# A change to a kernel

A Trainium2 kernel in raw Bass. Each change is traced through the code before it is run; then its result is given, and at the end why.

## The inputs

The reference program's inputs, by name, type and shape:

~~~text
x: float32 [256, 512]
src: int32 [4352]
dst: int32 [4352]
edge_weight: float32 [4352]
L0_gnn_W: float32 [512, 512]
L0_gnn_b: float32 [512]
L0_mix_W_qkv: float32 [512, 1536]
L0_mix_random_matrix: float32 [64, 32]
L0_mix_W_out: float32 [512, 512]
L0_mix_b_out: float32 [512]
L0_ffn_Wg: float32 [512, 8]
L0_ffn_bg: float32 [8]
L0_ffn_W1: float32 [8, 512, 64]
L0_ffn_b1: float32 [8, 64]
L0_ffn_W2: float32 [8, 64, 512]
L0_ffn_b2: float32 [8, 512]
L1_gnn_weight: float32 [512, 512]
L1_gnn_bias: float32 [512]
L1_mix_w_qkv: float32 [1536, 512]
L1_mix_b_qkv: float32 [1536]
L1_mix_w_proj: float32 [512, 512]
L1_mix_b_proj: float32 [512]
L1_mix_w_feat: float32 [256, 512]
L1_ffn_ln1_g: float32 [512]
L1_ffn_ln1_b: float32 [512]
L1_ffn_Wr: float32 [512, 64]
L1_ffn_codebook: float32 [64, 64]
L1_ffn_W1: float32 [64, 512, 64]
L1_ffn_b1: float32 [64, 64]
L1_ffn_W2: float32 [64, 64, 512]
L1_ffn_b2: float32 [64, 512]
L1_ffn_Ws1: float32 [512, 1024]
L1_ffn_bs1: float32 [1024]
L1_ffn_Ws2: float32 [1024, 512]
L1_ffn_bs2: float32 [512]
L1_ffn_ffln_g: float32 [512]
L1_ffn_ffln_b: float32 [512]
L1_ffn_Wf1: float32 [512, 64]
L1_ffn_bf1: float32 [64]
L1_ffn_Wf2: float32 [64, 512]
L1_ffn_bf2: float32 [512]
~~~

## The kernel

This version passes the check below. Parts that the changes do not touch are left out, as marked.

~~~python
from contextlib import ExitStack
import numpy as np
import concourse.bass as bass
from concourse import mybir
ALU = mybir.AluOpType
ACT = mybir.ActivationFunctionType
F32 = mybir.dt.float32
F32R = mybir.dt.float32r
F16 = mybir.dt.float16
I32 = mybir.dt.int32
U32 = mybir.dt.uint32
P = 128
T = 256
D = 512
NT = T // P
KT = D // P
EDGES = 4352
ET = EDGES // P
# ... lines 19 to 25 left out
SHARED_GROUPS = 2
GROUPS = SHARED_GROUPS + E1 * DFF // D
UNITS = P * DFF // D
LN_EPS = 1e-5
NORM_EPS = 1e-6
DENOM_EPS = 1e-8
TEMP = 0.7
SHARED_SCALE = 0.25
LO_SCALE = 4096.0
VW = D // 2 + 2
ZW = D // 2 + HEADS // 2
HOTS = 8
# ... lines 38 to 44 stand in the diff
V0, GNN0, OUT0, UP0, DOWN0, GNN1, K1, Q1, V1, PROJ1, FFN1 = range(11)
STATIC_AT = K1
def ffn1_blocks():
    order = [("up", 0)]
    for g in range(GROUPS):
        if g + 1 < GROUPS:
            order.append(("up", g + 1))
        order.append(("down", g))
    return order
FFN1_ORDER = ffn1_blocks()
BLOCKS = FFN1 + len(FFN1_ORDER)
STEADY = FFN1_ORDER.index(("up", SHARED_GROUPS))
# ... lines 57 to 61 left out
def raw_index(i):
    return UNSPLIT + i + (1 if i >= STATIC_AT else 0)
RAW_STATIC = UNSPLIT + STATIC_AT
N_RAW = UNSPLIT + BLOCKS + 1
COL_B1_0, COL_LN_G, COL_LN_B, COL_FF_G, COL_FF_B, COL_BK, COL_BQ, COL_B1 = 0, 4, 8, 12, 16, 20, 24, 28
COL_BF1 = COL_B1 + 4 * GROUPS
COLS = COL_BF1 + 1
SM_R, SM_WG = 0, HD
SMALL = HD + KT * E0
ST_FEAT, ST_RF = 0, KT * M1
STATIC = ST_RF + KT * P
ROW_GNN1, ROW_PROJ1 = 0, 1
# ... lines 74 to 80 stand in the diff
SERIES = {
    "bn": LN, "mv": LN, "var": LN, "rstd": LN, "xn": NORMS,
    "turned": NORMS, "hi": CUTS, "lo": CUTS,
    "f": (("q", 1), ("k", 1), ("kv", 2), ("k1", 4), ("q1", 4), ("v1", 2)),
    "done": (("fold", 4), ("q", 1), ("k", 1), ("v", 2), ("g_a", 1), ("kv", 1), ("g_b", 1), ("z", 2),
             ("agg0", 2), ("o", 2),
             ("lg0", 1), ("s", 2), ("k1", 2), ("q1", 2), ("v1", 2), ("ksum1", 1),
             ("kv1", 2), ("p1", 2), ("r", 1), ("lg1", 1)),
}
def series(name):
    stage, _, what = name.rpartition("_")
    before = 0
    for other, times in SERIES.get(what, ()):
        if other == stage:
            return f"all_{what}", before
        before += times
    return name, 0
def nth(name, n):
    return series(name)[1] + n
def last_use(i):
    if i < FFN1:
        return (("v_done", 2), ("g_b_done", 1), ("o_done", 2), ("ffn0_up", 2),
# ... lines 103 to 109 stand in the diff
        sems = {}
        def sem(name):
            name = series(name)[0]
            if name not in sems:
                sems[name] = ctx.enter_context(nc.semaphore(name))
            return sems[name]
        bank = [ctx.enter_context(nc.psum_tensor(f"bank{i}", [P, 512], F32)) for i in range(8)]
        raw = sb("raw", [P, RAWS, 2048])
        w_hi = [sb(f"w_hi{i}", [P, 2048], F32R) for i in range(SLOTS)]
        w_lo = [sb(f"w_lo{i}", [P, 2048], F32R) for i in range(SLOTS)]
        st_hi = sb("static_hi", [P, STATIC], F32R)
        st_lo = sb("static_lo", [P, STATIC], F32R)
# ... lines 122 to 126 left out
        v_hi = sb("v_hi", [P, NT * 2 * VW], F32R)
        v_lo = sb("v_lo", [P, NT * 2 * VW], F32R)
        pr_hi = sb("proj_hi", [P, 1024], F32R)
        pr_lo = sb("proj_lo", [P, 1024], F32R)
        wide_hi = sb("wide_hi", [P, 2048], F32R)
        wide_lo = sb("wide_lo", [P, 2048], F32R)
# ... lines 133 to 136 left out
        fa = sb("fa", [P, 1024])
        fb = sb("fb", [P, 1024])
        adj_hi = sb("adj_hi", [P, 2, 512], F32R)
        adj_lo = sb("adj_lo", [P, 2, 512], F32R)
        sel = sb("sel", [P, (GROUPS - SHARED_GROUPS) * P], F16)
        rows = sb("rows", [P, 3, D])
        colsb = sb("colsb", [P, COLS])
        smr = sb("small_raw", [P, SMALL])
        b2s = sb("b2s", [E1 + 1, D])
        wf2s = sb("wf2s", [P, D])
        cbs = sb("cbs", [64, E1])
        bgs = sb("bgs", [P, E0])
# ... lines 149 to 157 stand in the diff
        ones32 = sb("ones32", [P, 2])
        pcol = sb("pcol", [P, 4])
        mhalf = sb("mhalf", [P, 2])
        warm = sb("warm", [P, 2])
        st = sb("bnst", [P, NT, 6])
        mv = sb("mv", [P, NT, 2])
        ve = sb("ve", [P, NT])
        rstd = sb("rstd", [P, NT])
        ve2 = sb("ve2", [P, NT])
        rstd2 = sb("rstd2", [P, NT])
        nrm = sb("nrm", [P, 2, 8])
        rden = sb("rden", [P, 2, 8])
# ... lines 170 to 181 left out
        deg = sb("deg", [P, NT])
# ... lines 183 to 188 left out
        hots = (adj_hi[:, :, :].rearrange("p a b -> p (a b)"), adj_lo[:, :, :].rearrange("p a b -> p (a b)"),
                st_hi[:, 0:4 * T], st_lo[:, 0:4 * T], w_hi[spare][:, 0:4 * T], w_hi[spare][:, 4 * T:8 * T],
                w_lo[spare][:, 0:4 * T], w_lo[spare][:, 4 * T:8 * T])
        assert len(hots) == HOTS and spare == UP0
        def flat(t):
            return t[:, :, :].rearrange("p a b -> p (a b)")
        def f32(ap):
            return ap.bitcast(F32)
        def tile_of(t, tt):
            return t[:, 0:KT * T].rearrange("p (k t) -> p k t", k=KT)[:, :, tt * P:(tt + 1) * P]
        def tile_of_bank(b):
            return bank[b][:, :].rearrange("p (k t) -> p k t", k=KT)
        def values(t, tt, at=0, to=D // 2):
            return t[:, 2 * tt * VW:2 * (tt + 1) * VW].rearrange("p (m c) -> p m c", m=2)[:, :, at:to]
        def halves(b):
# ... lines 204 to 212 stand in the diff
                if r >= RAWS + UNSPLIT:
                    sp.wait_ge(sem("raw_used"), at(r - RAWS - UNSPLIT + 1, lap, BODY))
                elif r >= RAWS:
                    sp.wait_ge(sem("fold_done"), nth("fold_done", 2 * (r - RAWS) + 2))
                sp.dma_start(raw[:, r % RAWS, :], stream[at(r, lap, BODY)]).then_inc(sem(f"raw_in{r % RAWS}"), 16)
            sp.dma_start(smr[:, :], small).then_inc(sem("small_in"), 16)
            load(0)
            sp.dma_start(bgs[:, :], bg[0, :].partition_broadcast(P)).then_inc(sem("bg_in"), 16)
            load(1)
            sp.dma_start(colsb[:, :], cols).then_inc(sem("cols_in"), 16)
            sp.dma_start(rows[0:2, ROW_V1, :], rows0).then_inc(sem("rows0_in"), 16)
            load(2)
            sp.dma_start(b2s[0:E0, :], b2_0).then_inc(sem("b2_0_in"), 16)
            sp.dma_start(b2s[E1:E1 + 1, :], rows1[3:4, :]).then_inc(sem("shared_in"), 16)
            sp.dma_start(cbs[:, :], codebook).then_inc(sem("codebook_in"), 16)
            sp.dma_start(rows[:, 0:2, :], rows1[0:2, :].partition_broadcast(P)).then_inc(sem("rows1_in"), 16)
            steady = N_RAW - LAPS * BODY
            for r in range(3, steady):
                load(r)
                if r == 10:
                    sp.wait_ge(sem("o_done"), nth("o_done", 2))
                    sp.dma_start(rows[:, ROW_V1, :], rows1[ROW_V1, :].partition_broadcast(P))\
                      .then_inc(sem("v1_row_in"), 16)
                if r == 14:
                    sp.wait_ge(sem("ffn0_out"), 2)
                    sp.dma_start(b2s[0:E1, :], b2_1).then_inc(sem("b2_1_in"), 16)
                    sp.wait_ge(sem("wf2_zero"), 1)
                    sp.dma_start(wf2s[64:P, :], wf2).then_inc(sem("wf2_in"), 16)
                    sp.dma_start(wf2s[0:1, :], rows1[4:5, :]).then_inc(sem("wf2_in"), 16)
            with sp.Fori(0, LAPS) as lap:
                for k in range(BODY):
                    load(steady + k, lap)
            sp.wait_ge(sem("y_done"), 2)
            sp.dma_start(out[0:P, :], xs[:, 0, :]).then_inc(sem("stored"), 16)
            for h in range(2):
                a = slice(h * 256, (h + 1) * 256)
                sp.wait_ge(sem("y_done"), 3 + h)
                sp.dma_start(out[P:2 * P, a], xs[:, 1, a]).then_inc(sem("stored"), 16)
            sp.wait_ge(sem("stored"), 16 * 3)
        @block.gpsimd
        def _(pool):
# ... lines 254 to 271 left out
            rsqrt("ln0")
            def base1():
                pool.wait_ge(sem("rows1_in"), 16)
                for n, row in enumerate((ROW_GNN1, ROW_PROJ1)):
                    for tt in range(NT):
# ... lines 277 to 280 left out
                        pool.tensor_tensor(base[:, tt, :], (base if n else xs)[:, tt, :], rows[:, row, :],
# ... lines 282 to 300 left out
        def _(pe):
# ... lines 302 to 325 left out
            def keep_clock(n, b, operand):
                for _ in range(n):
                    pe.matmul(bank[b][:, :], operand[:, 0:P], operand[:, 0:512], start=True, stop=True)
# ... lines 329 to 344 left out
            def edges(j):
# ... lines 346 to 348 left out
                for h in range(2):
# ... lines 350 to 352 left out
                    ins = pe.matmul(bank[h][:, :], lhs, hot[:, T:3 * T], start=(j == 0), stop=(j == ET - 1))
# ... lines 354 to 356 left out
            def fold(n, m):
# ... lines 358 to 365 left out
            def query(m):
                pe.wait_ge(sem("ln0_lo"), nth("ln0_lo", 2))
                pe.wait_ge(sem("fold_lo"), nth("fold_lo", 2))
                for kt in range(KT):
                    a = slice(kt * 512 + m * P, kt * 512 + (m + 1) * P)
                    b = slice(kt * T, (kt + 1) * T)
                    ins = mm3(bank[2][:, m * T:(m + 1) * T], wide_hi[:, a], wide_lo[:, a], xT_hi[:, b], xT_lo[:, b],
# ... lines 373 to 375 left out
            def key(tt):
                pe.wait_ge(sem("fold_lo"), nth("fold_lo", 4))
                for kt in range(KT):
                    a = slice(kt * T + tt * P, kt * T + (tt + 1) * P)
                    b = slice(kt * 512 + T, kt * 512 + 2 * T)
                    ins = mm3(bank[3][:, tt * T:(tt + 1) * T], xT_hi[:, a], xT_lo[:, a], wide_hi[:, b],
                              wide_lo[:, b], kt == 0, kt == KT - 1)
                if tt == 1:
                    ins.then_inc(sem("k_done"), 1)
            def key_values(m):
                pe.wait_ge(sem("k_lo"), nth("k_lo", 1))
                pe.wait_ge(sem("v_lo"), nth("v_lo", 2))
                pe.wait_ge(sem("value_ones"), NT)
                for tt in range(NT):
                    a = slice(tt * T + m * P, tt * T + (m + 1) * P)
                    b = slice((2 * tt + m) * VW, (2 * tt + m + 1) * VW)
                    ins = mm3(bank[2 + m][:, 0:VW], kf_hi[:, a], kf_lo[:, a], v_hi[:, b], v_lo[:, b],
# ... lines 393 to 399 stand in the diff
                if TURN_AT <= j < TURN_AT + NT:
                    turn("ln0", j - TURN_AT)
                if FOLD_AT <= j < FOLD_AT + 2 * KT:
                    fold((j - FOLD_AT) // KT, (j - FOLD_AT) % KT)
                if j in (QUERY_AT, QUERY_AT + 1):
                    query(j - QUERY_AT)
                if j in (KEY_AT, KEY_AT + 1):
                    key(j - KEY_AT)
                if VALUE_AT <= j < VALUE_AT + NT * KT:
                    tokens_out("v_done", (4, 5), V0, (j - VALUE_AT) // KT, ((j - VALUE_AT) % KT,))
                if GNN_AT <= j < GNN_AT + KT:
# ... lines 411 to 413 left out
            tokens_out("g_b_done", (6, 7), GNN0, 1)
            def aggregate(tag, part, tt, hs=(0, 1)):
                for h in hs:
                    a = slice(part * T + tt * P, part * T + (tt + 1) * P)
                    b = slice(h * D, (h + 1) * D)
                    ins = mm3(bank[tt][:, :], adj_hi[:, h, a], adj_lo[:, h, a], pr_hi[:, b], pr_lo[:, b],
                              h == 0, h == 1)
                    if h == 1:
                        ins.then_inc(sem(tag), 1)
            pe.wait_ge(sem("kv_lo"), nth("kv_lo", 1))
            for tt in range(NT):
                for m in range(2):
                    a = slice(m * T + tt * P, m * T + (tt + 1) * P)
# ... lines 427 to 449 stand in the diff
                    .then_inc(sem("o_done"), 1)
            def spread(tag, g, n, lap=None):
                if g:
                    pe.wait_ge(sem(f"{tag}_act_lo"), at(nth(f"{tag}_act_lo", 2 * g - 2), lap, BODY))
                units = sel[:, n * P:(n + 1) * P] if lap is None else sel[:, bass.ds(lap * (2 * P) + n * P, P)]
                pe.matmul(bank[6 + g % 2][:, 0:T], units, combT16[:, :], start=True, stop=True)\
                  .then_inc(sem(f"{tag}_spread"), 1)
            def up_part(tag, i, g, j, mm):
                for kt in range(KT):
                    a = slice(kt * D + (2 * j + mm) * P, kt * D + (2 * j + mm + 1) * P)
                    b = slice(kt * T, (kt + 1) * T)
# ... lines 461 to 475 left out
            def down_part(i, g, tt, m, first, last=False):
                a = slice((g % 2) * 1024 + m * T + tt * P, (g % 2) * 1024 + m * T + (tt + 1) * P)
                b = slice(m * D, (m + 1) * D)
                return mm3(bank[tt][:, :], wide_hi[:, a], wide_lo[:, a], w_hi[i % SLOTS][:, b],
# ... lines 480 to 511 left out
                    a = slice(kt * T + tt * P, kt * T + (tt + 1) * P)
                    b = slice(SM_WG + kt * E0, SM_WG + (kt + 1) * E0)
                    ins = pe.matmul(bank[4][:, 8 + tt * 8:16 + tt * 8], fb[:, a], smr[:, b], start=(kt == 0),
                                    stop=(kt == KT - 1))
                return ins
            pe.wait_ge(sem("cols_in"), 16)
            pe.wait_ge(sem(f"raw_in{RAW_STATIC % RAWS}"), nth(f"raw_in{RAW_STATIC % RAWS}", 16 * (RAW_STATIC // RAWS + 1)))
            keep_clock(9, 0, adj_hi[:, 0, :])
            turn("ln1", 0)
            for kt in range(KT):
                a = slice(ST_RF + kt * P, ST_RF + (kt + 1) * P)
                ins = pe.matmul(bank[4][:, 0:1], raw[:, RAW_STATIC % RAWS, a], colsb[:, COL_FF_B + kt:COL_FF_B + kt + 1],
# ... lines 524 to 530 stand in the diff
            pe.wait_ge(sem("x1"), 2)
            pe.wait_ge(sem("ln1_hi"), nth("ln1_hi", 2))
            first = [(w_hi[UP0 % SLOTS][:, kt * D:kt * D + P], w_lo[UP0 % SLOTS][:, kt * D:kt * D + P],
                      xT_hi[:, kt * T:(kt + 1) * T], xT_lo[:, kt * T:(kt + 1) * T]) for kt in range(KT)]
            early(bank[2][:, 0:T], first, "b")
            after_low(bank[2][:, 0:T], first, "b", "ln1_lo", 2)
            up_part("ffn0", UP0, 0, 0, 1)
            for tt in range(NT):
                pe.wait_ge(sem("comb0"), tt + 1)
                ins = pe.transpose(bank[5][:, tt * P:(tt + 1) * P], comb[:, tt, :], ident[:, :])
            ins.then_inc(sem("comb0_turned"), 1)
            up_part("ffn0", UP0, 0, 1, 0)
# ... lines 543 to 570 left out
            def features(n, name, b):
                pe.wait_ge(sem(f"{name}_lo"), nth(f"{name}_lo", 2))
                for tt in range(NT):
                    for kt in range(KT):
                        a = slice(n * 1024 + kt * T + tt * P, n * 1024 + kt * T + (tt + 1) * P)
                        f = slice(ST_FEAT + kt * M1, ST_FEAT + (kt + 1) * M1)
                        ins = mm3(bank[b][:, tt * M1:(tt + 1) * M1], wide_hi[:, a], wide_lo[:, a], st_hi[:, f],
# ... lines 578 to 598 left out
            for tt in range(NT):
                a = slice(tt * M1, (tt + 1) * M1)
                pe.matmul(bank[7][:, 0:M1], ones[:, :], kf_hi[:, a], start=(tt == 0), stop=False)
                ins = pe.matmul(bank[7][:, 0:M1], ones[:, :], kf_lo[:, a], start=False, stop=(tt == NT - 1))
            ins.then_inc(sem("ksum1_done"), 1)
            pe.wait_ge(sem("v1_lo"), nth("v1_lo", 2))
            for m in range(2):
# ... lines 606 to 612 left out
                for tt in range(NT):
                    a = slice(tt * M1 + m * P, tt * M1 + (m + 1) * P)
                    b = slice(tt * D, (tt + 1) * D)
                    ins = mm3(bank[(6, 2)[m]][:, :], kf_hi[:, a], kf_lo[:, a], v_hi[:, b], v_lo[:, b], tt == 0,
# ... lines 617 to 632 left out
            for tt in range(NT):
                grouped(bank[2 + tt][:, :], token_parts(v_hi, v_lo, PROJ1, tt), "a", "y1_lo", 2).then_inc(sem("p1_done"), 1)
# ... lines 635 to 639 left out
            for tt in range(NT):
                turn("ln4", tt, True)
                keep_clock((10, 8)[tt], 0, st_hi[:, :])
# ... lines 643 to 672 left out
                          stop=True).then_inc(sem("f2_done"), 1)
            halves_of = ((0, D // 2), (D // 2, D))
            pe.wait_ge(sem("base3"), 1)
            keep_clock(4, 0, st_hi[:, :])
            router_and_f("f1_done", 2, 0, P, "ln5", 1)
            turn("ln5", 1)
            pe.wait_ge(sem("wf2_in"), 32)
            pe.wait_ge(sem("f2_ones"), 1)
            f2(4, 0, *halves_of[0])
            router_and_f("f1_done", 2, P, 2 * P, "ln5", 2)
            f2(3, 0, *halves_of[1])
            f2(5, 1, *halves_of[0])
# ... lines 685 to 692 stand in the diff
                r = raw_index(i)
                act.wait_ge(sem(f"raw_in{r % RAWS}"), at(nth(f"raw_in{r % RAWS}", 16 * (r // RAWS + 1)), lap, 16))
                if i >= SLOTS:
                    event, n = last_use(i - SLOTS)
                    act.wait_ge(sem(event), at(nth(event, n), lap, BODY))
                act.activation(w_hi[i % SLOTS][:, :], raw[:, r % RAWS, :], ACT.Copy).then_inc(sem("hi_cut"), 1)
            def high_static():
                r = RAW_STATIC
                act.wait_ge(sem("static_scaled"), 1)
                act.activation(st_hi[:, :], raw[:, r % RAWS, 0:STATIC], ACT.Copy).then_inc(sem("static_hi_cut"), 1)
            def high(tag, o, i, wait, n, scale=1.0):
                act.wait_ge(sem(wait), nth(wait, n))
                act.activation(o, i, ACT.Copy, scale=scale).then_inc(sem(f"{tag}_hi"), 1)
            def high_turned(tag, o, tt):
                high(tag, tile_of(o, tt), tile_of_bank(6 + tt), f"{tag}_turned", tt + 1)
            def affine_high(tag, g, b, tt):
# ... lines 709 to 714 left out
                high(tag, tile_of(xT_hi, tt), tile_of(fb, tt), f"{tag}_affine", 2 * tt + 2)
            def high_fold(n, h):
                high("fold", folded(wide_hi, n, h), bank[2 + 2 * n + h][:, :].rearrange("p (m c) -> p m c", m=2),
# ... lines 718 to 721 left out
            act.wait_ge(sem("ew_cut"), 2)
            for j in range(ET):
                act.wait_ge(sem("hot_src"), j + 1)
                hot = hots[j % HOTS]
                ins = act.activation(hot[:, 2 * T:3 * T], f32(hot[:, T:2 * T]), ACT.Copy, scale=f32(ew_hi[:, j:j + 1]))
                if j in ACT_LO:
                    ins = act.activation(hot[:, 3 * T:4 * T], f32(hot[:, T:2 * T]), ACT.Copy, scale=ew_lo[:, j:j + 1])
                ins.then_inc(sem("hot_w"), 1)
                if j in (8, 9):
                    high_turned("ln0", xT_hi, j - 8)
                if j in (10, 11, 13, 15):
                    n = (10, 11, 13, 15).index(j)
                    high_fold(n // 2, n % 2)
                if j in (12, 19, 30):
                    high_block((12, 19, 30).index(j))
                if j == 20:
                    elu_exp("q", fa[:, 0:512], fa[:, 512:1024])
                if j == 21:
                    high("q", qf_hi[:, :], fb[:, 0:512], "q_f", 1)
                if j == 22:
                    elu_exp("k", fb[:, 512:1024], xn[:, 0, :])
                if j == 23:
                    high("k", kf_hi[:, :], xn[:, 1, :], "k_f", 1)
# ... lines 745 to 760 stand in the diff
                act.wait_ge(sem("ln1_turned"), nth("ln1_turned", tt + 1))
                act.activation(tile_of(fb, tt), tile_of_bank(6 + tt), ACT.Copy).then_inc(sem("ln1_full"), 1)
                high_turned("ln1", xT_hi, tt)
            for tt in range(NT):
                act.wait_ge(sem("negmax0"), tt + 1)
                act.activation(pe_[:, tt, 0:E0], lg[:, tt, 0:E0], ACT.Exp, bias=wk[:, tt, 0:1],
                               accum_out=wk[:, tt, 1:2]).then_inc(sem("sum0"), 1)
            def hidden(tag, func, g, col, lap=None):
                for j in range(2):
                    act.wait_ge(sem(f"{tag}_up"), at(nth(f"{tag}_up", 2 * g + j + 1), lap, BODY))
                    if g:
                        act.wait_ge(sem(f"{tag}_act_lo"), at(nth(f"{tag}_act_lo", 2 * g - 1 + j), lap, BODY))
# ... lines 773 to 782 left out
            for tt in range(NT):
                high_turned("ln2", xT_hi, tt)
            high_block(8)
            for tt in range(NT):
                high("sup", pr_hi[:, tt * D:(tt + 1) * D], bank[tt][:, :], "s_done", tt + 1)
            for name, n, f, sq in (("k1", 0, fa, flat(xn)), ("q1", 1, fb, fa)):
                for h in range(2):
                    a = slice(h * 512, (h + 1) * 512)
                    high(name, wide_hi[:, n * 1024 + h * 512:n * 1024 + (h + 1) * 512], f[:, a], f"{name}_f",
# ... lines 792 to 804 left out
            high("kp", kf_hi[:, :], fb[:, 512:1024], "kp", 2, M1 ** -0.5)
            high_block(11)
            for tt in range(NT):
                high("v1", v_hi[:, tt * D:(tt + 1) * D], xn[:, tt, :], "v1_f", tt + 1)
# ... lines 809 to 814 left out
            high("qp", qf_hi[:, :], bank[3][:, :], "qp_turned", 1, M1 ** -0.5)
            for m in range(2):
                high("kv1", xT_hi[:, m * D:(m + 1) * D], bank[(6, 2)[m]][:, :], "kv1_done", m + 1)
            for h in range(2):
                high("y1", v_hi[:, h * 512:(h + 1) * 512], bank[4 + h][:, :], "y1_turned", h + 1)
# ... lines 820 to 845 left out
            for tt in range(NT):
                a = slice(tt * P, (tt + 1) * P)
                high_turned("ln5", xT_hi, tt)
# ... lines 849 to 853 left out
        def _(dve):
# ... lines 855 to 865 left out
            def normalize(tag, tile, tt, out):
                dve.wait_ge(sem(f"{tag}_rstd"), nth(f"{tag}_rstd", tt + 1))
                dve.tensor_scalar(out, tile, mv[:, tt, 0:1], rstd[:, tt:tt + 1], ALU.subtract,
                                  ALU.mult).then_inc(sem(f"{tag}_xn"), 1)
            def low(tag, o, i, hi, n=1):
                dve.wait_ge(sem(f"{tag}_hi"), nth(f"{tag}_hi", n))
                dve.tensor_tensor(o, i, f32(hi), ALU.subtract).then_inc(sem(f"{tag}_lo"), 1)
            def low_turned(tag, lo, hi, tt):
                low(tag, tile_of(lo, tt), tile_of_bank(6 + tt), tile_of(hi, tt), tt + 1)
            def low_block(i, lap=None):
                dve.wait_ge(sem("hi_cut"), at(i + 1, lap, BODY))
                dve.tensor_tensor(w_lo[i % SLOTS][:, :], raw[:, raw_index(i) % RAWS, :],
                                  f32(w_hi[i % SLOTS][:, :]), ALU.subtract).then_inc(sem("raw_used"), 1)
            def low_static():
                dve.wait_ge(sem("static_hi_cut"), 1)
                dve.tensor_tensor(st_lo[:, :], raw[:, RAW_STATIC % RAWS, 0:STATIC], f32(st_hi[:, :]),
                                  ALU.subtract).then_inc(sem("raw_used"), 1)
            x_tiles = [xs[:, tt, :] for tt in range(NT)]
            xn_tiles = [xn[:, tt, :] for tt in range(NT)]
            fa_tiles = [fa[:, tt * D:(tt + 1) * D] for tt in range(NT)]
            dve.memset(ones32[:, :], 1.0).then_inc(sem("ones32_made"), 1)
            dve.wait_ge(sem("ones32_made"), 1)
            dve.tensor_copy(ones[:, :], ones32[:, 0:1].to_broadcast([P, P])).then_inc(sem("ones_made"), 1)
            for tt in range(NT):
                dve.tensor_copy(values(v_hi, tt, D // 2, VW), ones32[:, 0:1].unsqueeze(2).to_broadcast([P, 2, 2]))
                dve.tensor_scalar(values(v_lo, tt, D // 2, VW), ones32[:, 0:1].unsqueeze(2).to_broadcast([P, 2, 2]),
                                  0.0, None, ALU.mult).then_inc(sem("value_ones"), 1)
            for q in range(4):
# ... lines 894 to 902 stand in the diff
                if j >= HOTS:
                    dve.wait_ge(sem("hot_used"), j - HOTS + 1)
                dve.tensor_scalar(hots[j % HOTS][:, T:2 * T], iota[:, :], edge_f[:, 0, j:j + 1], None,
                                  ALU.is_equal).then_inc(sem("hot_src"), 1)
            def hot_target(j):
                return dve.tensor_scalar(hots[j % HOTS][:, 0:T], iota[:, :], edge_f[:, 1, j:j + 1], None, ALU.is_equal)
            def hot_rest(j):
                return dve.tensor_scalar(hots[j % HOTS][:, 3 * T:4 * T], iota[:, :], edge_f[:, 0, j:j + 1],
                                         ew_lo[:, j:j + 1], ALU.is_equal, ALU.mult)
            hot_source(0)
# ... lines 913 to 921 stand in the diff
                    folded(wide_hi, n, h), 2 * n + h + 1)
            for j in range(ET):
                if j > 1:
                    hot_source(j)
                ins = hot_target(j) if j else None
                if j not in ACT_LO:
                    ins = hot_rest(j)
                ins.then_inc(sem("hot"), 1)
                if j in (3, 4):
                    stats("ln0", x_tiles[j - 3], j - 3, f"x{j - 3}_in", 16)
                if j in (5, 6):
                    normalize("ln0", x_tiles[j - 5], j - 5, xn_tiles[j - 5])
                if j in (10, 11):
# ... lines 935 to 946 stand in the diff
                    dve.tensor_scalar(pcol[64:P, 2:3], pcol[64:P, 0:1], -64.0, None, ALU.add).then_inc(sem("pmod"), 1)
                    dve.wait_ge(sem("pmod"), 1)
                    dve.tensor_scalar(sel[:, :], sel[:, :], pcol[:, 2:3], pcol[:, 3:4], ALU.is_equal,
                                      ALU.mult).then_inc(sem("sel_made"), 1)
                if j in (14, 22, 31):
                    low_block((14, 22, 31).index(j))
                if j == 20:
                    dve.wait_ge(sem("q_done"), nth("q_done", 1))
                    dve.tensor_scalar(fa[:, 0:512], bank[2][:, :], 0.0, None, ALU.min).then_inc(sem("q_min"), 1)
                if j == 21:
                    dve.wait_ge(sem("q_exp"), 1)
                    dve.scalar_tensor_tensor(out=fb[:, 0:512], in0=bank[2][:, :], scalar=0.0, in1=fa[:, 512:1024],
                                             op0=ALU.max, op1=ALU.add).then_inc(sem("q_f"), 1)
                if j == 22:
                    dve.wait_ge(sem("k_done"), nth("k_done", 1))
                    dve.tensor_scalar(fb[:, 512:1024], bank[3][:, :], 0.0, None, ALU.min).then_inc(sem("k_min"), 1)
                    low("q", qf_lo[:, :], fb[:, 0:512], qf_hi[:, :])
                if j == 23:
                    dve.wait_ge(sem("k_exp"), 1)
                    dve.scalar_tensor_tensor(out=xn[:, 1, :], in0=bank[3][:, :], scalar=0.0, in1=xn[:, 0, :],
                                             op0=ALU.max, op1=ALU.add).then_inc(sem("k_f"), 1)
                if j == 24:
                    low("k", kf_lo[:, :], xn[:, 1, :], kf_hi[:, :])
# ... lines 970 to 975 stand in the diff
            dve.wait_ge(sem("blockmask"), 1)
            dve.wait_ge(sem("q_lo"), nth("q_lo", 1))
            for m in range(2):
                dve.tensor_tensor(fb[:, m * ZW:m * ZW + 256], bank[2 + m][:, 0:256], blockmask[:, :],
                                  ALU.mult).then_inc(sem("kv_f"), 1)
                dve.tensor_tensor(fb[:, m * ZW + 256:(m + 1) * ZW], blockmask[:, 0:256:HD],
                                  bank[2 + m][:, 256:257].to_broadcast([P, 4]), ALU.mult).then_inc(sem("ksums"), 1)
            for h in range(2):
# ... lines 984 to 1000 stand in the diff
                                            z_banks[tt][m][:, 0:256].rearrange("p (h f) -> p h f", h=4),
                                            rden[:, tt, 4 * m:4 * m + 4].unsqueeze(2).to_broadcast([P, 4, HD]), ALU.mult)
                ins.then_inc(sem("z_xn"), 1)
            dve.wait_ge(sem("deg"), 1)
            dve.reciprocal(degr[:, :], deg[:, :]).then_inc(sem("degr"), 1)
            for tt in range(NT):
                low_turned("z", v_lo, v_hi, tt)
            dve.wait_ge(sem("degr"), 1)
            for tt in range(NT):
# ... lines 1010 to 1015 stand in the diff
                dve.wait_ge(sem("mixed0"), tt + 1)
                dve.tensor_tensor(xs[:, tt, :], bank[2 + tt][:, :], base[:, tt, :], ALU.add).then_inc(sem("x1"), 1)
                stats("ln1", x_tiles[tt], tt, "x1", tt + 1)
                normalize("ln1", x_tiles[tt], tt, xn_tiles[tt])
            for tt in range(NT):
                dve.wait_ge(sem("ln1_full"), tt + 1)
                low("ln1", tile_of(xT_lo, tt), tile_of(fb, tt), tile_of(xT_hi, tt), tt + 1)
            def select(n, tt, k):
                w = (E0, E1)[n]
                dve.max(top[:, tt, :], lg[:, tt, 0:w]).then_inc(sem(f"top{n}"), 1)
                dve.wait_ge(sem(f"top{n}"), nth(f"top{n}", tt + 1))
# ... lines 1027 to 1030 left out
            def spread_halves(n, b):
# ... lines 1032 to 1036 left out
                dve.scalar_tensor_tensor(out=combT16[64:P, :], in0=b[64:P, 0:T], scalar=LO_SCALE,
                                         in1=combT16[64:P, :], op0=ALU.mult, op1=ALU.subtract)\
# ... lines 1039 to 1058 left out
            def hidden(tag, g, routed, lap=None):
                for j in range(2):
# ... lines 1061 to 1073 left out
                    else:
                        dve.tensor_scalar(wide_hi[:, o], fa[:, a], SHARED_SCALE, None, ALU.mult)\
                           .then_inc(sem(f"{tag}_act_hi"), 1)
                        dve.wait_ge(sem(f"{tag}_act_hi"), nth(f"{tag}_act_hi", 2 * g + j + 1))
                        dve.scalar_tensor_tensor(out=wide_lo[:, o], in0=fa[:, a], scalar=SHARED_SCALE,
                                                 in1=f32(wide_hi[:, o]), op0=ALU.mult, op1=ALU.subtract)\
# ... lines 1080 to 1083 left out
                    dve.tensor_copy(wide_hi[:, o], fb[:, a]).then_inc(sem(f"{tag}_act_hi"), 1)
                    dve.wait_ge(sem(f"{tag}_act_hi"), at(nth(f"{tag}_act_hi", 2 * g + j + 1), lap, BODY))
                    dve.tensor_tensor(wide_lo[:, o], fb[:, a], f32(wide_hi[:, o]), ALU.subtract)\
# ... lines 1087 to 1095 left out
            low_block(5)
# ... lines 1097 to 1105 left out
            low_block(6)
            low_block(7)
            for tt in range(NT):
                low("sup", pr_lo[:, tt * D:(tt + 1) * D], bank[tt][:, :], pr_hi[:, tt * D:(tt + 1) * D], tt + 1)
# ... lines 1110 to 1114 left out
            for name, n, f, sq, col in (("k1", 0, fa, flat(xn), COL_BK), ("q1", 1, fb, fa, COL_BQ)):
# ... lines 1116 to 1121 left out
                for h in range(2):
                    a = slice(h * 512, (h + 1) * 512)
                    o = slice(n * 1024 + h * 512, n * 1024 + (h + 1) * 512)
                    low(name, wide_lo[:, o], f[:, a], wide_hi[:, o], h + 1)
# ... lines 1126 to 1131 left out
                else:
                    low_block(8)
            def low_scaled(tag, lo, i, hi):
                dve.wait_ge(sem(f"{tag}_hi"), nth(f"{tag}_hi", 1))
                dve.scalar_tensor_tensor(out=lo, in0=i, scalar=M1 ** -0.5, in1=f32(hi), op0=ALU.mult,
                                         op1=ALU.subtract).then_inc(sem(f"{tag}_lo"), 1)
            low_scaled("kp", kf_lo[:, :], fb[:, 512:1024], kf_hi[:, :])
            dve.wait_ge(sem("v1_row_in"), 16)
            for tt in range(NT):
                dve.wait_ge(sem("v1_done"), nth("v1_done", tt + 1))
                dve.tensor_tensor(xn[:, tt, :], bank[4 + tt][:, :], rows[:, ROW_V1, :], ALU.add)\
                   .then_inc(sem("v1_f"), 1)
            for tt in range(NT):
                a = slice(tt * D, (tt + 1) * D)
                low("v1", v_lo[:, a], xn[:, tt, :], v_hi[:, a], tt + 1)
            negative_norms(1, "q1")
            low_block(9)
            low_block(10)
            low_scaled("qp", qf_lo[:, :], bank[3][:, :], qf_hi[:, :])
            for m in range(2):
                a = slice(m * D, (m + 1) * D)
                low("kv1", xT_lo[:, a], bank[(6, 2)[m]][:, :], xT_hi[:, a], m + 1)
            dve.wait_ge(sem("ksum1_done"), nth("ksum1_done", 1))
            for tt in range(NT):
                q = fb[:, tt * M1:(tt + 1) * M1]
                dve.tensor_tensor_reduce(q, q, bank[7][:, 0:M1], M1 ** -0.5, DENOM_EPS, ALU.mult, ALU.add,
                                         deg[:, tt:tt + 1]).then_inc(sem("den1"), 1)
            dve.wait_ge(sem("den1"), 2)
            dve.reciprocal(degr[:, :], deg[:, :]).then_inc(sem("denr1"), 1)
            for h in range(2):
                a = slice(h * 512, (h + 1) * 512)
                low("y1", v_lo[:, a], bank[4 + h][:, :], v_hi[:, a], h + 1)
# ... lines 1164 to 1174 left out
            for tt in range(NT):
# ... lines 1176 to 1183 left out
                dve.tensor_scalar(xn[:, tt, :], xs[:, tt, :], mv[:, tt, 0:1], rstd2[:, tt:tt + 1], ALU.subtract,
                                  ALU.mult).then_inc(sem("ln4_xn"), 1)
            affine("ln4", COL_LN_G, COL_LN_B, 1)
            for tt in range(NT):
                low("ln4", tile_of(xT_lo, tt), tile_of(fb, tt), tile_of(xT_hi, tt), tt + 1)
# ... lines 1189 to 1193 left out
            low_block(11)
# ... lines 1195 to 1213 left out
            def ffn1_step(n, lap=None, cut=True):
# ... lines 1215 to 1217 left out
                if cut:
                    low_block(FFN1 + n + SLOTS, lap)
            hidden("ffn1", 0, False)
            low_block(12)
            hidden("ffn1", 1, False)
            spread_halves(1, bank[4])
            low_block(13)
            for n in range(STEADY):
                low_block(FFN1 + n + SLOTS)
# ... lines 1227 to 1249 left out
def blocks_of(m):
    return m.reshape(KT, P, -1).transpose(1, 0, 2).reshape(P, -1)
def interleaved(m):
    e, h, c = m.shape
    return m.reshape(e, h // UNITS, UNITS, c).transpose(1, 0, 2, 3).reshape(e * h, c)
def kernel(**inputs):
    import concourse.bacc as bacc
    from concourse.bass_utils import run_bass_kernel_spmd
    w = {k: np.asarray(v) for k, v in inputs.items()}
# ... lines 1259 to 1271 left out
    static = np.zeros((P, 2048), np.float32)
    static[:, ST_FEAT:ST_RF] = blocks_of(w["L1_mix_w_feat"].T)
    static[:, ST_RF:ST_RF + KT * P] = blocks_of(np.concatenate([w["L1_ffn_Wr"], w["L1_ffn_Wf1"]], 1))
    packed = [blocks_of(b) for b in blocks]
    packed.insert(RAW_STATIC, static)
    cols = np.zeros((P, COLS), np.float32)
    b1_0 = interleaved(w["L0_ffn_b1"][:, :, None])
    b1 = np.concatenate([interleaved(b[:, :, None]) for b in w["L1_ffn_b1"].reshape(-1, D // DFF, DFF)])
    for at, v in ((COL_B1_0, b1_0), (COL_LN_G, w["L1_ffn_ln1_g"]), (COL_LN_B, w["L1_ffn_ln1_b"]),
                  (COL_FF_G, w["L1_ffn_ffln_g"]), (COL_FF_B, w["L1_ffn_ffln_b"]), (COL_BK, w["L1_mix_b_qkv"][0:D]),
                  (COL_BQ, w["L1_mix_b_qkv"][D:2 * D]), (COL_B1, w["L1_ffn_bs1"]), (COL_B1 + 8, b1)):
        v = v.reshape(-1, P).T
        cols[:, at:at + v.shape[1]] = v
    cols[64:P, COL_BF1] = w["L1_ffn_bf1"]
    small = np.zeros((P, SMALL), np.float32)
# ... lines 1287 to 1294 stand in the diff
                           w["L1_ffn_bf2"]]),
        "codebook": w["L1_ffn_codebook"].T, "b2_0": w["L0_ffn_b2"], "b2_1": w["L1_ffn_b2"],
        "wf2": w["L1_ffn_Wf2"],
    }
    arrays = {k: np.ascontiguousarray(v) for k, v in arrays.items()}
    nc = bacc.Bacc("TRN2", target_bir_lowering=False, num_devices=1)
    aps = {k: nc.dram_tensor(k, v.shape, mybir.dt.from_np(v.dtype), kind="ExternalInput").ap()
           for k, v in arrays.items()}
    out = nc.dram_tensor("out", (T, D), F32, kind="ExternalOutput").ap()
    gnn_kernel(nc, out=out, **aps)
    r = run_bass_kernel_spmd(nc, [arrays], core_ids=[0])
    return r.results[0]["out"]
~~~

## The check

Each version is built for the chip and then run in the instruction-level simulator with its race detector on. The run must end, and the outputs must be finite and agree with the reference within bounds. A version can fail by a data race, a semaphore race, a deadlock, NaN or inf, wrong values, a read of memory that it has not written, or a refusal by the build. The simulator fills memory that was never written with NaN and refuses most reads of bytes that still belong to an earlier tile.

## Change 1, to the kernel above

~~~diff
--- before.py
+++ after.py
@@ -38,7 +38,7 @@
 FOLD_AT, TURN_AT, QUERY_AT, KEY_AT, VALUE_AT = 4, 5, 12, 14, 16
 GNN_AT = VALUE_AT + NT * KT
 KV_AT = (30, 32)
-ACT_LO = ()
+ACT_LO = tuple(range(1, 20, 2))
 SLOTS = 4
 RAWS = 4
 UNSPLIT = 2
@@ -74,7 +74,7 @@
 ROW_V1 = 2
 NORMS = (("ln0", 2), ("z", 2), ("ln1", 2), ("ln2", 2), ("ln4", 2), ("ln5", 2))
 LN = (("ln0", 2), ("ln1", 2), ("ln2", 2), ("ln3", 2), ("ln5", 2))
-CUTS = (("ln0", 2), ("fold", 4), ("q", 1), ("k", 1), ("v", 2), ("pr_a", 1), ("adj", 2), ("kv", 1), ("pr_b", 1),
+CUTS = (("ln0", 2), ("fold", 4), ("q", 1), ("k", 1), ("v", 2), ("rows", 1), ("pr_a", 1), ("adj", 2), ("kv", 1), ("pr_b", 1),
         ("z", 2), ("ln1", 2),
         ("ln2", 2), ("sup", 2), ("k1", 2), ("q1", 2), ("kp", 1), ("v1", 2), ("qp", 1), ("kv1", 2), ("y1", 2),
         ("ln4", 2), ("ln5", 2))
@@ -103,7 +103,7 @@
                 ("ffn0_out", 2), ("s_done", 2), ("k1_done", 2), ("q1_done", 2), ("v1_done", 2), ("p1_done", 2))[i]
     kind, g = FFN1_ORDER[i - FFN1]
     return f"ffn1_{kind}", 2 * g + 2
-def gnn_kernel(nc, x, src, dst, ew, stream, cols, small, bg, rows0, rows1, codebook, b2_0, b2_1, wf2, out):
+def gnn_kernel(nc, x, edges, stream, cols, small, bg, rows0, rows1, codebook, b2_0, b2_1, wf2, out):
     with ExitStack() as ctx:
         def sb(name, shape, dt=F32):
             return ctx.enter_context(nc.sbuf_tensor(name, shape, dt))
@@ -149,9 +149,8 @@
         ident = sb("ident", [P, P])
         iota = sb("iota", [P, T])
         blockmask = sb("blockmask", [P, 256])
-        edge_i = sb("edge_i", [P, 2, ET], I32)
+        edge_i = sb("edge_i", [P, 3, ET], I32)
         edge_f = sb("edge_f", [P, 2, ET])
-        ewf = sb("ewf", [P, ET])
         ew_hi = sb("ew_hi", [P, ET], F32R)
         ew_lo = sb("ew_lo", [P, ET])
         ones = sb("ones", [P, P], F32R)
@@ -204,9 +203,10 @@
             return b[:, :].rearrange("p (m c) -> p m c", m=2)
         def folded(t, n, h):
             return t[:, :].rearrange("p (m c) -> p m c", m=KT)[:, 2 * h:2 * h + 2, n * T:(n + 1) * T]
+        ewf = edge_i[:, 2, :].bitcast(F32)
         @block.sync
         def _(sp):
-            sp.dma_start(edge_i[:, 0, :], src).then_inc(sem("src_in"), 16)
+            sp.dma_start(edge_i[:, 2, :], edges[:, 2, :]).then_inc(sem("ew_in"), 16)
             for tt in range(NT):
                 sp.dma_start(xs[:, tt, :], x[tt * P:(tt + 1) * P, :]).then_inc(sem(f"x{tt}_in"), 16)
             def load(r, lap=None):
@@ -393,7 +393,7 @@
                               tt == 0, tt == NT - 1)
                 if m == 1:
                     ins.then_inc(sem("kv_done"), 1)
-            for _ in range(12):
+            for _ in range(8):
                 pe.matmul(bank[0][:, 0:P], ident[:, :], ident[:, :], start=True, stop=True)
             for j in range(ET):
                 edges(j)
@@ -427,23 +427,25 @@
                     b = slice(m * ZW, (m + 1) * ZW)
                     ins = mm3(z_banks[tt][m][:, 0:ZW], qf_hi[:, a], qf_lo[:, a], wide_hi[:, b], wide_lo[:, b], True, True)
                 ins.then_inc(sem("z_done"), 1)
-            pe.wait_ge(sem("pr_b_lo"), nth("pr_b_lo", 1))
             pe.wait_ge(sem("ones_made"), 1)
+            pe.wait_ge(sem("adj_lo"), nth("adj_lo", 2))
             for tt in range(NT):
                 for h in range(2):
                     a = slice(tt * P, (tt + 1) * P)
-                    pe.matmul(bank[7][:, 2 * tt:2 * tt + 2], adj_hi[:, h, a], ones[:, 0:2], start=(h == 0), stop=False)
-                    ins = pe.matmul(bank[7][:, 2 * tt:2 * tt + 2], adj_lo[:, h, a], ones[:, 0:2], start=False,
+                    pe.matmul(bank[3][:, 384 + 2 * tt:386 + 2 * tt], adj_hi[:, h, a], ones[:, 0:2], start=(h == 0), stop=False)
+                    ins = pe.matmul(bank[3][:, 384 + 2 * tt:386 + 2 * tt], adj_lo[:, h, a], ones[:, 0:2], start=False,
                                     stop=(h == 1))
             ins.then_inc(sem("deg_done"), 1)
+            pe.wait_ge(sem("pr_b_lo"), nth("pr_b_lo", 1))
             aggregate("agg0_done", 0, 0)
             for tt in range(NT):
                 turn("z", tt)
             aggregate("agg0_done", 0, 1)
             weights_ready(pe, OUT0)
-            pe.wait_ge(sem("rows0_in"), 16)
-            for tt in range(NT):
-                pe.matmul(bank[2 + tt][:, :], f32(ones[0:2, :]), rows[0:2, ROW_V1, :], start=True, stop=False)
+            pe.wait_ge(sem("rows_lo"), nth("rows_lo", 1))
+            for tt in range(NT):
+                pe.matmul(bank[2 + tt][:, :], ones[0:2, :], wide_hi[0:2, 1024:1024 + D], start=True, stop=False)
+                pe.matmul(bank[2 + tt][:, :], ones[0:2, :], wide_lo[0:2, 1024:1024 + D], start=False, stop=False)
             for tt in range(NT):
                 pe.wait_ge(sem("z_hi"), nth("z_hi", tt + 1))
                 grouped(bank[2 + tt][:, :], token_parts(v_hi, v_lo, OUT0, tt), "a", "z_lo", tt + 1, False)\
@@ -524,7 +526,6 @@
                                 start=(kt == 0), stop=(kt == KT - 1))
             ins.then_inc(sem("shift_done"), 1)
             turn("ln1", 1)
-            keep_clock(3, 0, adj_hi[:, 0, :])
             logits0(0)
             logits0(1).then_inc(sem("lg0_done"), 1)
             weights_ready(pe, UP0)
@@ -685,8 +686,7 @@
             f2(0, 1, *halves_of[1])
         @block.scalar
         def _(act):
-            act.dma_start(edge_i[:, 1, :], dst).then_inc(sem("dst_in"), 16)
-            act.dma_start(ewf[:, :], ew).then_inc(sem("ew_in"), 16)
+            act.dma_start(edge_i[:, 0:2, :], edges[:, 0:2, :]).then_inc(sem("ends_in"), 16)
             act.wait_ge(sem("mhalf_made"), 1)
             act.activation(warm[:, :], mhalf[:, :], ACT.Exp)
             def high_block(i, lap=None):
@@ -745,16 +745,18 @@
                 if j in (25, 29):
                     tt = (j - 25) // 4
                     high("v", values(v_hi, tt), halves(bank[4 + tt]), "v_done", tt + 1)
+                if j == 30:
+                    high("rows", wide_hi[0:2, 1024:1024 + D], rows[0:2, ROW_V1, :], "rows0_in", 16)
                 if j == 31:
                     high("pr_a", pr_hi[:, 0:D], bank[6][:, :], "g_a_done", 1)
             for h in range(2):
                 high("adj", adj_hi[:, h, :], bank[h][:, :], "hot_used", ET)
             high("kv", wide_hi[:, 0:2 * ZW], fb[:, 0:2 * ZW], "ksums", 2)
+            high("pr_b", pr_hi[:, D:2 * D], bank[7][:, :], "g_b_done", 1)
             high_block(3)
-            high("pr_b", pr_hi[:, D:2 * D], bank[7][:, :], "g_b_done", 1)
+            for tt in range(NT):
+                high_turned("z", v_hi, tt)
             high_block(4)
-            for tt in range(NT):
-                high_turned("z", v_hi, tt)
             high_block(5)
             high_block(6)
             for tt in range(NT):
@@ -894,9 +896,8 @@
                 dve.memset(pcol[32 * q:32 * q + 32, 1:2], float(q))
             dve.memset(pcol[0:64, 3:4], 1.0)
             dve.memset(pcol[64:P, 3:4], 1.0 / LO_SCALE).then_inc(sem("pcol_made"), 1)
-            dve.wait_ge(sem("src_in"), 16)
-            dve.wait_ge(sem("dst_in"), 16)
-            dve.tensor_copy(edge_f[:, :, :], edge_i[:, :, :]).then_inc(sem("edges"), 1)
+            dve.wait_ge(sem("ends_in"), 16)
+            dve.tensor_copy(edge_f[:, :, :], edge_i[:, 0:2, :]).then_inc(sem("edges"), 1)
             dve.wait_ge(sem("edges"), 1)
             dve.wait_ge(sem("iota_made"), 1)
             def hot_source(j):
@@ -913,9 +914,9 @@
             hot_target(0)
             hot_source(1)
             dve.wait_ge(sem("ew_in"), 16)
-            dve.tensor_copy(ew_hi[:, :], ewf[:, :]).then_inc(sem("ew_cut"), 1)
+            dve.tensor_copy(ew_hi[:, :], ewf).then_inc(sem("ew_cut"), 1)
             dve.wait_ge(sem("ew_cut"), 1)
-            dve.tensor_tensor(ew_lo[:, :], ewf[:, :], f32(ew_hi[:, :]), ALU.subtract).then_inc(sem("ew_cut"), 1)
+            dve.tensor_tensor(ew_lo[:, :], ewf, f32(ew_hi[:, :]), ALU.subtract).then_inc(sem("ew_cut"), 1)
             dve.wait_ge(sem("ew_cut"), 2)
             def low_fold(n, h):
                 low("fold", folded(wide_lo, n, h), bank[2 + 2 * n + h][:, :].rearrange("p (m c) -> p m c", m=2),
@@ -935,12 +936,12 @@
                     low_turned("ln0", xT_lo, xT_hi, j - 10)
                 if j in (11, 13, 15, 17):
                     low_fold((j - 11) // 4, (j - 11) // 2 % 2)
-                if j == 12:
+                if j == 27:
                     dve.wait_ge(sem("heads_made"), 1)
                     dve.wait_ge(sem("pcol_made"), 1)
                     dve.tensor_scalar(blockmask[:, :], blockmask[:, :], pcol[:, 1:2], None,
                                       ALU.is_equal).then_inc(sem("blockmask"), 1)
-                if j == 13:
+                if j == 28:
                     dve.wait_ge(sem("pidx_made"), 1)
                     dve.tensor_copy(pcol[0:64, 2:3], pcol[0:64, 0:1])
                     dve.wait_ge(sem("experts_made"), 1)
@@ -970,6 +971,8 @@
                 if j in (26, 30):
                     tt = (j - 26) // 4
                     low("v", values(v_lo, tt), halves(bank[4 + tt]), values(v_hi, tt), tt + 1)
+                if j == 31:
+                    low("rows", wide_lo[0:2, 1024:1024 + D], rows[0:2, ROW_V1, :], wide_hi[0:2, 1024:1024 + D])
                 if j == 32:
                     low("pr_a", pr_lo[:, 0:D], bank[6][:, :], pr_hi[:, 0:D])
             dve.wait_ge(sem("kv_done"), nth("kv_done", 1))
@@ -984,17 +987,17 @@
                 low("adj", adj_lo[:, h, :], bank[h][:, :], adj_hi[:, h, :], h + 1)
             low("kv", wide_lo[:, 0:2 * ZW], fb[:, 0:2 * ZW], wide_hi[:, 0:2 * ZW])
             low("pr_b", pr_lo[:, D:2 * D], bank[7][:, :], pr_hi[:, D:2 * D])
-            low_block(3)
             for tt in range(NT):
                 dve.wait_ge(sem("z_done"), nth("z_done", tt + 1))
+                if tt == 1:
+                    dve.wait_ge(sem("deg_done"), 1)
                 for m in range(2):
                     dve.tensor_scalar(nrm[:, tt, 4 * m:4 * m + 4], z_banks[tt][m][:, 256:ZW], NORM_EPS, None,
                                       ALU.add).then_inc(sem("nrm"), 1)
                 dve.wait_ge(sem("nrm"), 2 * tt + 2)
                 dve.reciprocal(rden[:, tt, :], nrm[:, tt, :]).then_inc(sem("rden"), 1)
                 if tt == 1:
-                    dve.wait_ge(sem("deg_done"), 1)
-                    dve.tensor_copy(deg[:, :], bank[7][:, 0:4:2]).then_inc(sem("deg"), 1)
+                    dve.tensor_copy(deg[:, :], bank[3][:, 384:388:2]).then_inc(sem("deg"), 1)
                 dve.wait_ge(sem("rden"), tt + 1)
                 for m in range(2):
                     ins = dve.tensor_tensor(xn[:, tt, m * 256:(m + 1) * 256].rearrange("p (h f) -> p h f", h=4),
@@ -1010,6 +1013,7 @@
                 dve.wait_ge(sem("agg0_done"), nth("agg0_done", tt + 1))
                 dve.scalar_tensor_tensor(out=base[:, tt, :], in0=bank[tt][:, :], scalar=degr[:, tt:tt + 1],
                                          in1=xs[:, tt, :], op0=ALU.mult, op1=ALU.add).then_inc(sem("mixed0"), 1)
+            low_block(3)
             low_block(4)
             for tt in range(NT):
                 dve.wait_ge(sem("o_done"), nth("o_done", tt + 1))
@@ -1287,8 +1291,8 @@
     small[0:HD, 0:FD] = small[HD:P, FD:HD] = w["L0_mix_random_matrix"]
     small[:, SM_WG:] = blocks_of(w["L0_ffn_Wg"])
     arrays = {
-        "x": w["x"], "src": w["src"].reshape(P, ET), "dst": w["dst"].reshape(P, ET),
-        "ew": w["edge_weight"].reshape(P, ET), "stream": np.stack(packed), "cols": cols, "small": small,
+        "x": w["x"], "edges": np.stack([w["src"].reshape(P, ET), w["dst"].reshape(P, ET),
+                                        w["edge_weight"].reshape(P, ET).view(np.int32)], 1), "stream": np.stack(packed), "cols": cols, "small": small,
         "bg": w["L0_ffn_bg"].reshape(1, E0),
         "rows0": np.stack([w["L0_gnn_b"], w["L0_mix_b_out"]]),
         "rows1": np.stack([w["L1_gnn_bias"], w["L1_mix_b_proj"], w["L1_mix_b_qkv"][2 * D:], w["L1_ffn_bs2"],
~~~

### Trace

**1. Hunks in order.**
- `ACT_LO` becomes the odd j from 1 to 19. ACT then writes `hot[:, 3*T:4*T]`, and DVE skips `hot_rest`.
- `CUTS` gains `("rows", 1)` between v and pr_a, which shifts later counts on `all_hi` and `all_lo`.
- The signature takes `edges`. `edge_i` is [P,3,ET], and `ewf` is a bitcast of its plane 2. The DMAs now raise `ew_in` (SP) and `ends_in` (ACT).
- The warm matmuls on bank 0 drop from 12 to 8.
- The degree matmuls move from bank 7 to bank 3, columns 384:388, ahead of the `pr_b_lo` wait. The bias matmul of OUT0 now reads `wide_hi/lo[0:2, 1024:1536]`.
- `keep_clock(3, ...)` is removed.
- ACT gains the rows cut at j=30. pr_b moves before block 3, and z before block 4.
- DVE: the mask work moves to j=27 and 28, the rows low cut is at j=31, `low_block(3)` moves after mixed0, and the `deg_done` wait moves earlier.
- The host packs `edges`.

**2. Edge inputs.** The host stacks src, dst and the int32 view of the weights on axis 1, giving [128,3,34]. `edges[:, 0:2, :]` fills planes 0 and 1, and `edges[:, 2, :]` fills plane 2. The bytes are disjoint, each transfer has its own semaphore, and there is no cast. DVE waits `ends_in` 16 before copying `edge_i[:, 0:2, :]` to the [P,2,ET] `edge_f`, and waits `ew_in` 16 before reading `ewf`. The bitcast keeps 4-byte elements. All renamed reads have writers.

**3. Hot tiles.** j=0: not in `ACT_LO`, so `ins = hot_rest(0)`. j=1: `ins = hot_target(1)`, so `ins` is not None. j=19 goes to ACT, and j=20 to 33 to DVE. Can ACT write a slot that is still read? At j=9 (slot 1), DVE's `hot_source` waits `hot_used` 2 before `hot_src`, and ACT waits `hot_src` 10. The old reader is finished. `scale=ew_lo[:, j:j+1]` is an fp32 [P,1] operand, covered by ACT's wait on `ew_cut` 2. The value is one_hot times ew_lo, which is what `hot_rest` computed. `hot_w` is raised by the second activation.
PE's waits are in left-out lines. The printed matmul reads `hot[:, T:3*T]`, half of which ACT writes, so a `hot_w` wait must already stand ahead of it; `start=(j == 0)` there also makes it the first of the group. The place of the low matmul is not printed.
When DVE later reuses slot 5 at j=21 after ACT's j=13, `hot_used` 14 orders it.

**4. Series counts.** ACT's hi order is k at 23, v at 25 and 29, rows at 30, pr_a at 31, adj, kv, pr_b, z. DVE's lo order is k at 24, v at 26 and 30, rows at 31, pr_a at 32, adj, kv, pr_b, z. Both match `CUTS`. Each shared semaphore has one incrementing engine in the printed lines. `deg_done`, `rows0_in` and `ends_in` are not series members. No wait can be met by the wrong increment.

**5. Rows in `wide_hi[0:2, 1024:1536]`.** This region held folded weights (kt=2), read by `query` and `key` at j=12 to 15. Does anything order ACT's write at j=30 after those reads? ACT waited `k_f` at j=23, DVE raised it after `k_done`, and that is on the last key matmul; PE matmuls complete in order, as the Trainium skill's TensorE page states. DVE's write to `wide_lo` at j=31 follows its own `k_done` wait at j=22.
Overlap with kv: VW = 258 and `ZW = D // 2 + HEADS // 2`. The four-per-half heads give 260, so kv occupies 0:520, below 1024.
Source: `rows0_in` 16 is waited by ACT, and DVE gets it through `rows_hi`. The SP overwrite of `rows[:, ROW_V1]` waits `o_done` 2, which follows PE's `rows_lo` wait, so both new readers are finished.

**6. Bias matmul.** Stationary is `ones[0:2, :]` F32R, moving is [2,512] F32R, and out is one full bank. hi starts the group, lo accumulates, and `grouped(..., False)` continues. The sum is ones times (hi+lo), which equals the former row sum to split precision. Both operands have one dtype.

**7. Degree in bank 3.** The `bank[2 + m][:, 0:VW]` kv sums in bank 3 were read by DVE before `ksums`. PE waited `kv_lo` before z, so those reads are over. For each tt, h=0 starts and the three others accumulate. tt=1's start clears bits of tt=0's finished columns but not their data. z data in columns 0:260 is complete by PE order and disjoint from 384:388.
Can DVE read bank 3 while PE writes the degree? The PSUM page makes the same bank and quadrant a collision even at different columns. DVE's tt=1 reads now follow `deg_done`. The tt=0 reads may overlap the degree matmuls and are safe only if `z_banks[0]` excludes bank 3. The definition of `z_banks` is left out. The printed placement of the wait before tt=1's first PSUM read fits bank 3 being in `z_banks[1]`, but does not prove it.
`adj_lo` 2 is below the `kv_lo` count already waited, so it passes at once and orders adj_hi/lo.

**8. Reuse of bank 3.** The copy reads 384 and 386, both written. It precedes `z_xn` on DVE; `turn("z", 1)` needs the second `z_xn`, and the bias matmul comes after that. The overwrite is ordered.
Banks 6 and 7 are rewritten by turn z only after `pr_b_lo`, which still precedes `aggregate`.

**9. Deadlock over the moved blocks.** ACT: kv, pr_b, block 3, z, block 4. Block 3 is raw 5 (slot 1), whose load waits the fourth `fold_done` only. w_hi[3] held hots; ACT's adj wait on `hot_used` 34 frees it. PE's z needs `kv_lo`; `pr_b_lo` needs `pr_b_hi`, now earlier. DVE's z steps need `z_done` and `deg_done`, neither needing block 3's low half. `z_hi` comes after block 3, mixed0 needs agg0, and then `low_block(3)` finds `hi_cut` 4.
`load(9)` waits `raw_used` 4. Its first use is block 6 (raw_index 9) on ACT, after z. OUT0 is block 2, low at j=31. `load(10)` waits `raw_used` 5, from `low_block(4)`, whose raw 6 load needed only `raw_used` 1. No cycle forms.

**10. Rest.** The mask work at j=27 and 28 keeps its waits; `blockmask` is read after the loop, behind its wait. The removed `keep_clock` carried no wait, and its bank 0 output is not read. `high_turned("z", v_hi)` overwrites v after kv, through `z_turned`.

**11. Weighing.** No certain fault was found. The riskiest new access is the degree write into bank 3 beside the z reads, which the `deg_done` wait ahead of tt=1's reads closes as far as the printed lines show. The unseen `z_banks` and the unseen low matmul in `edges` leave the residual doubt, with a bank race as the likeliest alternative. The forecast is a pass.

Verdict before the run: it passes the check (chance of passing: 87 in 100).

### Result

The version passed the check. It also gave the right result on a Trainium2 chip.

## Why change 1 passed

A near version failed with a data race:

~~~text
PsumBankConflict: PSUM bank conflict (core 0): PE WRITE(bank7) and the earlier Activation READ(bank7) both use PSUM bank 7, partitions 0-31, and nothing orders them: the earlier instruction is Activation instruction #67 and engine PE is only synchronized with Activation instructions through #66.
Prior Instruction I-1742 : ACT Activation wait:S[all_done]>=11 out=[dt.float32r@proj_hi_set+512:[[1024, 128], [1, 512]]] in=[dt.float32@bank7_set:[[512, 128], [1, 512]], 0, 1, 0] func=ActivationFunctionType.Copy  update:S[all_hi]++1
[cut]
~~~

From that version to this one:

~~~diff
--- before.py
+++ after.py
@@ -433,6 +433,6 @@
                 for h in range(2):
                     a = slice(tt * P, (tt + 1) * P)
-                    pe.matmul(bank[7][:, 2 * tt:2 * tt + 2], adj_hi[:, h, a], ones[:, 0:2], start=(h == 0), stop=False)
-                    ins = pe.matmul(bank[7][:, 2 * tt:2 * tt + 2], adj_lo[:, h, a], ones[:, 0:2], start=False,
+                    pe.matmul(bank[3][:, 384 + 2 * tt:386 + 2 * tt], adj_hi[:, h, a], ones[:, 0:2], start=(h == 0), stop=False)
+                    ins = pe.matmul(bank[3][:, 384 + 2 * tt:386 + 2 * tt], adj_lo[:, h, a], ones[:, 0:2], start=False,
                                     stop=(h == 1))
             ins.then_inc(sem("deg_done"), 1)
@@ -990,4 +990,6 @@
             for tt in range(NT):
                 dve.wait_ge(sem("z_done"), nth("z_done", tt + 1))
+                if tt == 1:
+                    dve.wait_ge(sem("deg_done"), 1)
                 for m in range(2):
                     dve.tensor_scalar(nrm[:, tt, 4 * m:4 * m + 4], z_banks[tt][m][:, 256:ZW], NORM_EPS, None,
@@ -996,6 +998,5 @@
                 dve.reciprocal(rden[:, tt, :], nrm[:, tt, :]).then_inc(sem("rden"), 1)
                 if tt == 1:
-                    dve.wait_ge(sem("deg_done"), 1)
-                    dve.tensor_copy(deg[:, :], bank[7][:, 0:4:2]).then_inc(sem("deg"), 1)
+                    dve.tensor_copy(deg[:, :], bank[3][:, 384:388:2]).then_inc(sem("deg"), 1)
                 dve.wait_ge(sem("rden"), tt + 1)
                 for m in range(2):
~~~

The easiest place to break was the degree matmuls, which now run ahead of PE's `pr_b_lo` wait. In the original kernel they wrote bank 7 after that wait, and the wait covered ACT's read of `bank[7]` for pr_b. In the near version they still wrote bank 7 but stood after only `kv_lo`, `ones_made` and `adj_lo`, none of which follows the pr_b cut. The message names that pair: PE WRITE(bank7) against ACT's copy into `proj_hi_set+512`, with PE synchronized only through Activation #66, likely the kv cut just before it.

This version writes `bank[3][:, 384 + 2 * tt:386 + 2 * tt]`. Earlier kv reads of bank 3 finished before `kv_lo`, and the z sums occupy columns 0:260. Disjoint columns alone would not help: the PSUM page makes the bank and 32-partition quadrant the unit of collision, and the message reports the same unit. So `deg_done` is now waited before DVE's first tt=1 read of z, instead of just before the degree copy. A version in bank 3 with the later wait is not run. `pr_b_lo` still precedes `aggregate`, which reads `pr_hi` and `pr_lo`, and the z turns, which are the next to write banks 6 and 7.

The trace in hindsight. The forecast was right. Step 7 decided it: it found the degree write in bank 3, noted that different columns do not save it, and closed the tt=1 reads with `deg_done`. Step 8 kept the later reuse of banks 6 and 7 behind `pr_b_lo`. The trace did not say why the degree had to leave bank 7 once it moved ahead of `pr_b_lo`, which is what the near run shows. Steps 3, 7 and 8 leaned on left-out lines: PE's `hot_w` wait and low matmul in `edges`, the definition of `z_banks`, and the body of `turn`. The pass settles those doubts for the checker, and the chip run gave the right result.

To carry over. When PE matmuls are moved ahead of a wait, check which other engine's reads of their PSUM bank that wait covered. If they change bank, order every other engine's access to the new bank as well, even at different columns.
